# A change to a kernel

A Trainium2 kernel in raw Bass. Each change is traced through the code before it is run; then its result is given, and at the end why.

## The inputs

The reference program's inputs, by name, type and shape:

~~~text
x: float32 [8, 256, 1024]
itok_B_0_2: int32 [8]
itok_B_0_23: int32 [8]
L0_cond_W: float32 [1024, 1024]
L0_cond_lora_A: float32 [5, 1024, 32]
L0_cond_lora_B_w: float32 [1024, 32]
L1_cond_W: float32 [1024, 1024]
L1_cond_b: float32 [1024]
L1_cond_lora_As: float32 [32, 1024, 16]
L1_cond_lora_Bs: float32 [32, 16, 1024]
~~~

## The kernel

This version passes the check below. Parts that the changes do not touch are left out, as marked.

~~~python
from contextlib import ExitStack
import concourse.bass as bass
from concourse import mybir
F32 = mybir.dt.float32
F32R = mybir.dt.float32r
I32 = mybir.dt.int32
ALU = mybir.AluOpType
COPY = mybir.ActivationFunctionType.Copy
P = 128
LORA0_SCALE = 16 / 32
LORA1_SCALE = 32 / 16
def two_layer_lora_kernel(nc, x, label0, slot1, w0, a0, b0w, w1, bias, a1, b1, out):
    B, S, D = x.shape
    NL, _, R0 = a0.shape
    NS, _, R1 = a1.shape
    KT = D // P
    ST = S // P
    CH = S
    PAIRS = D // CH
    G1 = B * R1
    NC = D + G1
    BLK = NC // 3
    H = D // 2
    UB = 48
    ONE = UB
    assert (S, D, R0, R1, B) == (256, 1024, 32, 16, 8)
    base = (nc.sbuf_base + 31) // 32 * 32
    HK = KT // 2
    V_HI, V_LO = 0, KT * NC * 4
    R_HI, R_LO = 2 * KT * NC * 4, 3 * KT * NC * 4
    LHS_HI = 4 * KT * NC * 4
    GR = P // 32
    RUN = CH // GR
    SLOT = KT * CH * 4
    LHS_LO = LHS_HI + 2 * SLOT
    RAW = LHS_LO + 2 * SLOT
    B0_ST = RAW + 2 * SLOT
    B0_RAW = B0_ST + KT * P * 4
    EYE = B0_RAW + KT * R0 * 4
    U_SUM = EYE + P * 4
    P_HI = U_SUM + 3 * S * 4
    P_LO = P_HI + D * 4
    Y = P_LO + D * 4
    SMALL = Y + 4 * H * 4
    OP = HK * H * 4
    def at(name, shape, dt, offset):
        size = 4
        for n in shape[1:]:
            size *= n
        assert base + offset + size <= nc.sbuf_usable_end
        return nc.alloc_sbuf_tensor_at(name, shape, dt, offset=base + offset)
    v_hi = at("v_hi", [P, KT, NC], F32R, V_HI)
    v_lo = at("v_lo", [P, KT, NC], F32R, V_LO)
    eye = at("eye", [P, P], F32, EYE)
# ... lines 55 to 59 left out
    b0a1_all = at("b0a1_all", [R0, G1], F32, SMALL + 320)
    w1_flat = at("w1_flat", [P, KT * NC], F32, V_LO)
    w1_raw = w1_flat[:, 0:KT * D].rearrange("p (ob i) -> p ob i", i=CH)
    a1_raw = w1_flat[:, KT * D:KT * NC].rearrange("p (t b r) -> p t b r", t=KT, b=B)
    eye_w1 = at("eye_w1", [P, KT, 32], F32, P_HI)
    eye_w0 = at("eye_w0", [P, KT, GR, RUN], F32, Y)
    r_hi = at("r_hi", [P, KT, NC], F32R, R_HI)
    r_lo = at("r_lo", [P, KT, NC], F32R, R_LO)
    lhs_hi = at("lhs_hi", [P, 2, KT, CH], F32R, LHS_HI)
    lhs_lo = at("lhs_lo", [P, 2, KT, CH], F32R, LHS_LO)
    raw = at("raw", [P, 2, KT * CH], F32, RAW)
    b0_st = at("b0_st", [P, KT, P], F32R, B0_ST)
    b0_raw = at("b0_raw", [P, KT, R0], F32, B0_RAW)
    t1_sum = at("t1_sum", [P, HK, H], F32, Y)
# ... lines 74 to 92 left out
    b1_raw = at("b1_raw", [P, D], F32, P_LO)
# ... lines 94 to 97 left out
    with ExitStack() as ctx:
        bank = [ctx.enter_context(nc.psum_tensor(f"bank{n}", [P, 512], F32)) for n in range(8)]
        def sem(name):
            return ctx.enter_context(nc.semaphore(name))
        index_in = sem("index_in")
        b0_in = sem("b0_in")
        w1_in = [sem(f"w1_in{c}") for c in range(3)]
        w0_in = [sem(f"w0_in{g}") for g in range(4)]
        a1_in = sem("a1_in")
        raw_in = [sem(f"raw_in{s}") for s in range(2)]
        bias_in = sem("bias_in")
        a0_in = sem("a0_in")
        b1_in = sem("b1_in")
        y_out = [sem(f"y_out{n}") for n in range(4)]
        index_steps = sem("index_steps")
        eye_steps = sem("eye_steps")
        b0_zero = sem("b0_zero")
        b0_hi_made = sem("b0_hi_made")
        b0_lo_made = sem("b0_lo_made")
        eye_w1_steps = sem("eye_w1_steps")
        eye_w0_steps = sem("eye_w0_steps")
        w1_eyed = sem("w1_eyed")
        w0_eyed = sem("w0_eyed")
        w1_turned = sem("w1_turned")
        r_hi_made = sem("r_hi_made")
        r_lo_made = sem("r_lo_made")
        w0_hi_made = sem("w0_hi_made")
        w0_lo_made = sem("w0_lo_made")
        v_done = sem("v_done")
        v_hi_made = sem("v_hi_made")
# ... lines 128 to 145 left out
        b1_zeroed = sem("b1_zeroed")
# ... lines 147 to 173 left out
        V_ORDER = [(0, 0), (0, 1), (1, 0), (1, 1), (0, 2), (1, 2)]
        V_FIRST = [(0, 0), (1, 0), (0, 1), (1, 1), (0, 2), (1, 2)]
        V_BANK = {(e, c): bank[3 * e + c] for e, c in V_ORDER}
        Q_BANK = [bank[3], bank[4], bank[2]]
        BANK_A, BANK_B, BANK_C, BANK_D, BANK_E, U_BANK = bank[:6]
        TURN_BANK = [bank[6], bank[7]]
        V_ALL = 6 * PAIRS
        R_ORDER = [(c, k) for c in range(3) for k in range(KT)]
        R_COLS = [slice(BLK * c, min(BLK * c + BLK, D)) for c in range(3)]
        A1_MADE = 2 * KT + 1
        R_BANK = [bank[(6, 7, 2, 5)[n % 4] if n < 2 * KT else 6 + n % 2] for n in range(3 * KT)]
        def r_count(c, k):
            return KT * c + k + 1 + (c == 2)
        def v_place(n):
            return V_FIRST[n] if n < 6 else V_ORDER[n % 6]
        C11, C12, C21, C22 = range(4)
        def quarter(t, g):
            return t[:, 0, HK * (g % 2):HK * (g % 2) + HK, P * (g // 2):P * (g // 2) + P]
        def v_part(t, r, c, kk):
            k = HK * r + 2 * kk
            return t[:, k:k + 2, H * c:H * c + H]
        @block.sync
        def _(sp):
            w0_v = w0.rearrange("(p t) (g c q) -> p t g c q", t=KT, g=GR, c=PAIRS)
            raw_w0 = raw[:, :, :].rearrange("p s (t g q) -> p s t g q", t=KT, g=GR)
            def load_w0_part(k):
                for t in (2 * k, 2 * k + 1):
                    sp.dma_start(raw_w0[:, 0, t, :, :], w0_v[:, t, :, 0, :]).then_inc(w0_in[k], 16)
            def load_w0(c):
                for g in range(GR):
                    sp.dma_start(raw_w0[:, c % 2, :, g, :], w0_v[:, :, g, c, :]).then_inc(raw_in[c % 2], 16)
            def load_w1(c):
                rows = R_COLS[c]
                for g in range(GR):
                    src = w1[rows, CH * g:CH * g + CH].rearrange("(ob ol) i -> ol ob i", ol=32)
                    sp.dma_start(w1_raw[32 * g:32 * g + 32, rows.start // 32:rows.stop // 32, :],
                                 src).then_inc(w1_in[c], 16)
            load_w0_part(0)
            sp.dma_start(index[0:1, 0:B], label0.rearrange("(o b) -> o b", o=1)).then_inc(index_in, 16)
            sp.dma_start(index[0:1, B:2 * B], slot1.rearrange("(o b) -> o b", o=1)).then_inc(index_in, 16)
            load_w1(0)
            for k in range(1, 4):
                load_w0_part(k)
            load_w1(1)
            load_w1(2)
            sp.wait_ge(index_steps, 4)
            for b in range(B):
                which = sp.value_load(index_ok[0:1, B + b:B + b + 1], min_val=0, max_val=NS - 1)
                src = a1[bass.DynSlice(which, 1), :, :].rearrange("o (p t) r -> p (o t) r", p=P)
                sp.dma_start(a1_raw[:, :, b, :], src).then_inc(a1_in, 16)
            load_w0(1)
            sp.dma_start(b0_raw[:, :, :], b0w.rearrange("(p t) r -> p t r", p=P)).then_inc(b0_in, 16)
            for c in range(2, PAIRS):
                sp.wait_ge(w0_lo_made, 4 * (c - 1))
                load_w0(c)
            def load_x(b):
                for g in range(GR):
                    src = x[bass.DynSlice(b, 1), :, CH * g:CH * g + CH].rearrange("o (sb sl) i -> sl (o sb) i", sl=32)
                    sp.dma_start(raw[32 * g:32 * g + 32, 0, :].rearrange("p (sb i) -> p sb i", i=CH),
                                 src).then_inc(raw_in[0], 16)
            def load_a0(b):
                lab = sp.value_load(index_ok[0:1, bass.DynSlice(b, 1)], min_val=0, max_val=NL - 1)
                for g in range(GR):
                    src = a0[bass.DynSlice(lab, 1), CH * g:CH * g + CH, :].rearrange(
                        "o (c r e) k -> r (o c) (e k)", c=PAIRS, e=2)
                    sp.dma_start(a0_raw[32 * g:32 * g + 32, :, :].rearrange("p (c e) k -> p c (e k)", e=2),
                                 src).then_inc(a0_in, 16)
            def load_b1(b):
                which = sp.value_load(index_ok[0:1, bass.DynSlice(b + B, 1)], min_val=0, max_val=NS - 1)
                src = b1[bass.DynSlice(which, 1), :, :].rearrange("o r n -> (o r) n")
                sp.dma_start(b1_raw[96:96 + R1, :], src).then_inc(b1_in, 16)
            sp.wait_ge(b0_lo_made, 1)
            load_a0(0)
            sp.wait_ge(b1_zeroed, 1)
            sp.dma_start(b1_raw[96 + R1:97 + R1, :], bias.rearrange("(o n) -> o n", o=1)).then_inc(bias_in, 16)
            load_b1(0)
            sp.wait_ge(w0_lo_made, 12)
            load_x(0)
            sp.wait_ge(x_turned, 4)
            load_x(1)
            def store(b, n):
                sp.wait_ge(c_made[n], b + 1)
                dst = out[bass.DynSlice(b, 1), P * (n // 2):P * (n // 2) + P, H * (n % 2):H * (n % 2) + H]
                sp.dma_start(dst.rearrange("o p n -> (o p) n"), y[:, n, :]).then_inc(y_out[n], 16)
            def next_adapters(b):
                sp.wait_ge(ac_a0l_made, b + 1)
                load_a0(b + 1)
                sp.wait_ge(b1_lo_made, b + 1)
                load_b1(b + 1)
            def next_x(b):
                sp.wait_ge(xt_made, 4 * b + 4)
                load_x(b + 2)
            def batch(b):
                next_adapters(b)
                next_x(b)
                for n in (C11, C22, C12, C21):
                    store(b, n)
# ... lines 271 to 281 left out
            for n in range(4):
                sp.wait_ge(y_out[n], 16 * B)
        @block.gpsimd
        def _(pool):
            nc.gpsimd.memset(eye[:, :], 0.0).then_inc(eye_steps, 1)
            pool.wait_ge(eye_steps, 1)
            nc.gpsimd.affine_select(out=eye[:, :], in_=eye[:, :], compare_op=ALU.not_equal, fill=1.0, base=0,
                                    pattern=[[-1, P]], channel_multiplier=1).then_inc(eye_steps, 1)
            pool.wait_ge(eye_steps, 2)
            def make_eye_w0(c, tiles, count):
                there = eye_w0[:, tiles, :, :]
                nc.gpsimd.memset(there, 0.0).then_inc(eye_w0_steps, 1)
                pool.wait_ge(eye_w0_steps, count + 1)
                nc.gpsimd.affine_select(out=there, in_=there, compare_op=ALU.not_equal, fill=1.0,
                                        base=tiles.start - RUN * c, pattern=[[1, tiles.stop - tiles.start],
                                                                             [-CH, GR], [-1, RUN]],
                                        channel_multiplier=KT).then_inc(eye_w0_steps, 1)
            def add_eye_w0(c, tiles):
                cols = slice(CH * tiles.start, CH * tiles.stop)
                there = raw[:, c % 2, cols]
                eyes = eye_w0[:, tiles, :, :].rearrange("p t g q -> p (t g q)")
                nc.gpsimd.tensor_tensor(there, there, eyes, ALU.add).then_inc(w0_eyed, 1)
            def part(k):
                return slice(2 * k, 2 * k + 2)
            def add_eye_w1(c, parts):
                pool.wait_ge(w1_in[c], 64)
                for n, (g, first, last) in parts:
                    if n:
                        pool.wait_ge(w1_eyed, n)
                    rows = slice(32 * g, 32 * g + 32)
                    start = D * 2 * g + (CH + 32) * first
                    there = w1_flat[rows, start:start + (CH + 32) * (last - first)].rearrange(
                        "p (k w) -> p k w", w=CH + 32)[:, :, 0:32]
                    nc.gpsimd.tensor_tensor(there, there, eye_w1[rows, first:last, :], ALU.add).then_inc(w1_eyed, 1)
            def w0_lo_pool(k):
                pool.wait_ge(w0_hi_made, k + 1)
                nc.gpsimd.tensor_tensor(lhs_lo[:, 0, part(k), :].rearrange("p t (e i) -> p t e i", e=2),
                                        raw[:, 0, 2 * CH * k:2 * CH * k + 2 * CH].rearrange("p (t i e) -> p t e i",
                                                                                            t=2, e=2),
                                        lhs_hi[:, 0, part(k), :].rearrange("p t (e i) -> p t e i",
                                                                           e=2).bitcast(F32),
                                        ALU.subtract).then_inc(w0_lo_made, 1)
            make_eye_w0(0, part(0), 0)
            nc.gpsimd.memset(eye_w1[:, :, :], 0.0).then_inc(eye_w1_steps, 1)
            for g in range(GR):
                pool.wait_ge(eye_w1_steps, g + 1)
                nc.gpsimd.affine_select(out=eye_w1[:, :, :], in_=eye_w1[:, :, :], compare_op=ALU.not_equal, fill=1.0,
                                        base=-32 * g, pattern=[[0, KT], [-1, 32]],
                                        channel_multiplier=1).then_inc(eye_w1_steps, 1)
            pool.wait_ge(w0_in[0], 32)
            pool.wait_ge(eye_w0_steps, 2)
            add_eye_w0(0, part(0))
            for k in range(1, 4):
                make_eye_w0(0, part(k), 2 * k)
            w0_lo_pool(0)
            pool.wait_ge(eye_w1_steps, 5)
            pool.wait_ge(w0_lo_made, 1)
            add_eye_w1(0, [(0, (0, 0, 8)), (1, (1, 0, 4))])
            pool.wait_ge(w1_eyed, 2)
            pool.wait_ge(eye_w0_steps, 8)
            for k in range(1, 4):
                pool.wait_ge(w0_in[k], 32)
                add_eye_w0(0, part(k))
                if k > 1:
                    w0_lo_pool(k - 1)
            w0_lo_pool(3)
            pool.wait_ge(w0_lo_made, 4)
            add_eye_w1(1, [(2, (1, 4, 8)), (3, (2, 0, 8))])
            add_eye_w1(2, [(4, (3, 0, 8))])
            pool.wait_ge(w1_eyed, 5)
            nc.gpsimd.memset(b0_st[:, :, :].bitcast(F32), 0.0).then_inc(b0_zero, 1)
            pool.wait_ge(b0_zero, 1)
            nc.gpsimd.memset(b1_raw[96:128, :], 0.0).then_inc(b1_zeroed, 1)
            pool.wait_ge(b1_zeroed, 1)
            for c in range(1, PAIRS):
                pool.wait_ge(w0_eyed, 3 + c)
                make_eye_w0(c, slice(0, KT), 6 + 2 * c)
                pool.wait_ge(eye_w0_steps, 8 + 2 * c)
                pool.wait_ge(raw_in[c % 2], 64 * (1 + (c == 3)))
                add_eye_w0(c, slice(0, KT))
            pool.wait_ge(w0_eyed, 7)
            def difference(step, total, new, old, kk, made):
                if step:
                    pool.wait_ge(made, 3 * kk + step)
                one, part, op = ((v_part(v_hi, *new, kk).bitcast(F32), v_part(v_hi, *old, kk), ALU.subtract),
                                 (total, v_part(v_lo, *old, kk), ALU.subtract),
                                 (total, v_part(v_lo, *new, kk), ALU.add))[step]
                nc.gpsimd.tensor_tensor(total, one, part.bitcast(F32), op).then_inc(made, 1)
            def t1_step(n):
                kk, step = divmod(n, 3)
                pool.wait_ge(v_lo_made, 12)
                difference(step, t1_sum[:, 2 * kk:2 * kk + 2, :], (0, 1), (0, 0), kk, t1_steps)
            def t3_step(n):
                kk, step = divmod(n, 3)
                pool.wait_ge(v_lo_made, 18 + 6 * kk)
                difference(step, t3_sum[kk][:, :, :], (1, 1), (0, 1), kk, t3_steps)
# ... lines 378 to 381 left out
            def adapter_columns(b):
                cols = bass.DynSlice(b * R1 + D, R1)
                nc.gpsimd.tensor_copy(ac[:, :, R0:UB], v_hi[:, :, cols].bitcast(F32)).then_inc(ac_c_made, 1)
                nc.gpsimd.tensor_copy(ac[:, :, 64 + R0:64 + UB], v_lo[:, :, cols].bitcast(F32)).then_inc(ac_c_made, 1)
            def b0a1_columns(b):
                nc.gpsimd.tensor_copy(b0a1[:, :], b0a1_all[:, bass.DynSlice(b * R1, R1)]).then_inc(ac_c_made, 1)
            def sums(b):
                def total(j, one, other, op):
                    nc.gpsimd.tensor_tensor(s_sum[:, j, :, :], one, other, op).then_inc(s_sum_made, 1)
                pool.wait_ge(xt_made, 4 * b)
                total(0, xt[:, 2, :, :], xt[:, 3, :, :], ALU.add)
                pool.wait_ge(s_sum_made, 4 * b - 3)
                total(1, s_sum[:, 0, :, :], xt[:, 0, :, :], ALU.subtract)
                total(2, xt[:, 0, :, :], xt[:, 2, :, :], ALU.subtract)
                pool.wait_ge(s_sum_made, 4 * b - 2)
                total(3, xt[:, 1, :, :], s_sum[:, 1, :, :], ALU.subtract)
# ... lines 398 to 400 left out
            pool.wait_ge(q_done, 3)
            nc.gpsimd.memset(ac[:, :, :].bitcast(F32), 0.0).then_inc(ac_zeroed, 1)
            pool.wait_ge(v_lo_made, V_ALL)
            pool.wait_ge(ac_zeroed, 1)
            adapter_columns(0)
            pool.wait_ge(ac_c_made, 2)
            nc.gpsimd.memset(u_st[32:64, :].bitcast(F32), 1.0).then_inc(u_zeroed, 1)
            pool.wait_ge(u_zeroed, 1)
            nc.gpsimd.memset(u_st[96:128, :].bitcast(F32), 0.0).then_inc(u_zeroed, 1)
            pool.wait_ge(u_zeroed, 2)
            pool.wait_ge(q_made, 3)
            nc.gpsimd.tensor_copy(b0a1_all[:, :], q[:, D:NC]).then_inc(b0a1_all_made, 1)
            pool.wait_ge(b0a1_all_made, 1)
            b0a1_columns(0)
# ... lines 415 to 421 left out
            def batch(b):
                pool.wait_ge(u_done, b + 1)
                adapter_columns(b + 1)
                pool.wait_ge(corr_done, b + 1)
                b0a1_columns(b + 1)
                for j in range(4):
                    pool.wait_ge(s_lo_made[j], b)
                sums(b + 1)
# ... lines 430 to 432 left out
        def _(act):
            def copy(out_ap, in_ap, made, scale=1.0):
                nc.scalar.activation(out_ap, in_ap, COPY, scale=scale).then_inc(made, 1)
            def w0_hi(c, g):
                act.wait_ge(w0_eyed, g + 1 if c == 0 else c + 4)
                copy(lhs_hi[:, c % 2, 2 * g:2 * g + 2, :].rearrange("p t (e i) -> p t e i", e=2),
                     raw[:, c % 2, 2 * CH * g:2 * CH * g + 2 * CH].rearrange("p (t i e) -> p t e i", t=2, e=2),
                     w0_hi_made)
            for n, (c, k) in enumerate(R_ORDER):
                if c == 0 and k % 2 == 0:
                    w0_hi(0, k // 2)
                if n == 2 * KT:
                    act.wait_ge(a1_in, 16 * B)
                    copy(r_hi[:, :, D:NC], a1_raw.rearrange("p t b r -> p t (b r)"), r_hi_made,
                         LORA1_SCALE)
                act.wait_ge(w1_turned, n + 1)
                cols = R_COLS[c]
                copy(r_hi[:, k, cols], R_BANK[n][:, 0:cols.stop - cols.start], r_hi_made)
            act.wait_ge(b0_in, 16)
            act.wait_ge(b0_zero, 1)
            copy(b0_st[:, :, 0:R0], b0_raw[:, :, :], b0_hi_made)
            act.wait_ge(raw_in[1], 64)
            for g in range(4):
                w0_hi(1, g)
            for n in range(V_ALL):
                e, c = v_place(n)
                it = 2 * (n // 6) + e
                act.wait_ge(v_done, n + 1)
                copy(v_hi[:, it, BLK * c:BLK * c + BLK], V_BANK[e, c][:, 0:BLK], v_hi_made)
                if n % 6 == 5 and n // 6 + 2 < PAIRS:
                    pair = n // 6 + 2
                    act.wait_ge(raw_in[pair % 2], 64 * (1 + pair % 2))
                    for g in range(4):
                        w0_hi(pair, g)
                if n == 6 * 3 - 1:
                    for g in range(4):
# ... lines 469 to 471 left out
            def t_high(j, kk, total):
                copy(t_hi[:, j, 2 * kk:2 * kk + 2, :], total, t_hi_made[j])
            def a0_high(b):
                act.wait_ge(a0_in, 64 * b + 64)
                copy(ac[:, :, 0:R0], a0_raw[:, :, :], ac_a0h_made)
            def b1_high(b):
                act.wait_ge(b1_in, 16 * b + 16)
                copy(p_hi[32:64, :], b1_raw[96:128, :], b1_hi_made)
                copy(p_hi[96:128, :], b1_raw[96:128, :], b1_hi_made)
            def a_high(b, g):
                act.wait_ge(xt_made, 4 * b - 3 + g)
                copy(quarter(lhs_hi, g), xt[:, g, :, :], a_hi_made[g])
            def s_high(b, j):
                act.wait_ge(s_sum_made, 4 * b - 3 + j)
                copy(s_hi[:, j, :, :], s_sum[:, j, :, :], s_hi_made[j])
# ... lines 487 to 566 left out
        def _(dve):
            def tt(out_ap, one, other, op, made):
                nc.vector.tensor_tensor(out_ap, one, other, op).then_inc(made, 1)
            def w0_lo(c, g):
                dve.wait_ge(w0_hi_made, 4 * c + g + 1)
                part = lhs_lo[:, c % 2, 2 * g:2 * g + 2, :].rearrange("p t (e i) -> p t e i", e=2)
                hi = lhs_hi[:, c % 2, 2 * g:2 * g + 2, :].rearrange("p t (e i) -> p t e i", e=2).bitcast(F32)
                tt(part, raw[:, c % 2, 2 * CH * g:2 * CH * g + 2 * CH].rearrange("p (t i e) -> p t e i", t=2, e=2),
                   hi, ALU.subtract, w0_lo_made)
            def adapter_numbers():
                dve.wait_ge(index_in, 32)
                nc.vector.tensor_copy(index_f[:, :], index[:, :]).then_inc(index_steps, 1)
                dve.wait_ge(index_steps, 1)
                for n, (lo, hi) in ((NL, (0, B)), (NS, (B, 2 * B))):
                    last = nc.vector.tensor_scalar(index_wrap[:, lo:hi], index_f[:, lo:hi], 0.0, float(n),
                                                   ALU.is_lt, ALU.mult)
                last.then_inc(index_steps, 1)
                dve.wait_ge(index_steps, 2)
                tt(index_f[:, :], index_f[:, :], index_wrap[:, :], ALU.add, index_steps)
                dve.wait_ge(index_steps, 3)
                for n, (lo, hi) in ((NL, (0, B)), (NS, (B, 2 * B))):
                    last = nc.vector.tensor_scalar(index_ok[:, lo:hi], index_f[:, lo:hi], 0.0, float(n - 1),
                                                   ALU.max, ALU.min)
                last.then_inc(index_steps, 1)
            def turn_w1(n):
                c, k = R_ORDER[n]
                cols = R_COLS[c]
                if k == 0:
                    dve.wait_ge(w1_in[c], 64)
                    dve.wait_ge(w1_eyed, (2, 4, 5)[c])
                before = [m for m in range(n) if R_BANK[m] is R_BANK[n]]
                if before:
                    dve.wait_ge(r_lo_made, r_count(*R_ORDER[before[-1]]))
                src = w1_raw[:, cols.start // 32:cols.stop // 32, :].rearrange("p ob (r k) -> p k ob r", k=KT)[:, k]
                nc.vector.transpose(
                    R_BANK[n][:, 0:cols.stop - cols.start].rearrange("p (ob ol) -> p ob ol",
                                                                            ol=32).bitcast(I32),
                    src.bitcast(I32)).then_inc(w1_turned, 1)
            adapter_numbers()
            turn_w1(0)
            for n, (c, k) in enumerate(R_ORDER):
                if n == 2 * KT:
                    dve.wait_ge(r_hi_made, A1_MADE)
                    nc.vector.scalar_tensor_tensor(out=r_lo[:, :, D:NC],
                                                   in0=a1_raw.rearrange("p t b r -> p t (b r)"),
                                                   scalar=LORA1_SCALE, in1=r_hi[:, :, D:NC].bitcast(F32),
# ... lines 613 to 615 left out
                dve.wait_ge(r_hi_made, r_count(c, k))
                cols = R_COLS[c]
                tt(r_lo[:, k, cols], R_BANK[n][:, 0:cols.stop - cols.start], r_hi[:, k, cols].bitcast(F32),
                   ALU.subtract, r_lo_made)
            dve.wait_ge(b0_hi_made, 1)
            tt(b0_st[:, :, 64:64 + R0], b0_raw[:, :, :], b0_st[:, :, 0:R0].bitcast(F32), ALU.subtract, b0_lo_made)
            for g in range(4):
                w0_lo(1, g)
            def turn_x(g, turned, made):
                rows = raw[:, 0, D * (g // 2):D * (g // 2) + D].rearrange("p (sb c r e) -> p sb c e r", sb=GR, c=PAIRS,
                                                                       e=2)
                for half in range(2):
                    c = 2 * (g % 2) + half
                    last = nc.vector.transpose(
                        turned[:, 2 * half:2 * half + 2, :].rearrange("p e (sb s) -> p sb e s", sb=GR).bitcast(I32),
                        rows[:, :, c, :, :].bitcast(I32))
                last.then_inc(made, 1)
            def t2_step(n):
                kk, step = divmod(n, 2)
                total = t2_sum[:, 2 * kk:2 * kk + 2, :]
                if step == 0:
                    dve.wait_ge(t1_steps, 3 * kk + 3)
                    dve.wait_ge(v_lo_made, 18 + 6 * kk)
                    tt(total, v_part(v_hi, 1, 1, kk).bitcast(F32), t1_sum[:, 2 * kk:2 * kk + 2, :], ALU.subtract,
                       t2_steps)
                else:
                    dve.wait_ge(t2_steps, 2 * kk + 1)
                    tt(total, total, v_part(v_lo, 1, 1, kk).bitcast(F32), ALU.add, t2_steps)
            def t4_step(n):
                kk, step = divmod(n, 2)
                total = t4_sum[:, 2 * kk:2 * kk + 2, :]
                if step == 0:
                    dve.wait_ge(t2_steps, 2 * kk + 2)
                    tt(total, v_part(v_hi, 1, 0, kk).bitcast(F32), t2_sum[:, 2 * kk:2 * kk + 2, :], ALU.subtract,
                       t4_steps)
                else:
                    dve.wait_ge(t4_steps, 2 * kk + 1)
                    tt(total, total, v_part(v_lo, 1, 0, kk).bitcast(F32), ALU.add, t4_steps)
            for n in range(V_ALL):
# ... lines 655 to 657 left out
                v_block = v_hi[:, it, BLK * c:BLK * c + BLK].bitcast(F32)
                tt(v_lo[:, it, BLK * c:BLK * c + BLK], V_BANK[e, c][:, 0:BLK], v_block, ALU.subtract, v_lo_made)
                if n == 19 or n == 20:
                    t2_step(n - 19)
                if n % 6 == 5 and n // 6 + 2 < PAIRS:
                    for g in range(4):
                        w0_lo(n // 6 + 2, g)
                if n == 6 * 3 - 1:
                    turn_banks = [TURN_BANK[g][:, :].rearrange("p (t s) -> p t s", t=HK) for g in range(2)]
                    dve.wait_ge(raw_in[0], 128)
                    turn_x(0, turn_banks[0], x_turned)
                    for g in range(4):
                        if g < 3:
# ... lines 671 to 673 left out
                        dve.wait_ge(a_hi_made[g], 1)
                        tt(quarter(lhs_lo, g), TURN_BANK[g % 2][:, :].rearrange("p (t s) -> p t s", t=HK),
                           quarter(lhs_hi, g).bitcast(F32), ALU.subtract, a_lo_made[g])
            def t_low(j, kk, total):
                dve.wait_ge(t_hi_made[j], kk + 1)
                tt(t_lo[:, j, 2 * kk:2 * kk + 2, :], total, t_hi[:, j, 2 * kk:2 * kk + 2, :].bitcast(F32),
                   ALU.subtract, t_lo_made[j])
            def a0_low(b):
                dve.wait_ge(ac_a0h_made, b + 1)
                tt(ac[:, :, 64:64 + R0], a0_raw[:, :, :], ac[:, :, 0:R0].bitcast(F32), ALU.subtract, ac_a0l_made)
            def b1_low(b):
                dve.wait_ge(b1_hi_made, 2 * b + 2)
                tt(p_lo[32:64, :], b1_raw[96:128, :], p_hi[96:128, :].bitcast(F32), ALU.subtract, b1_lo_made)
            def a_low(b, g):
                dve.wait_ge(a_hi_made[g], b + 1)
                tt(quarter(lhs_lo, g), xt[:, g, :, :], quarter(lhs_hi, g).bitcast(F32), ALU.subtract, a_lo_made[g])
            def s_low(b, j):
                dve.wait_ge(s_hi_made[j], b)
                tt(s_lo[:, j, :, :], s_sum[:, j, :, :], s_hi[:, j, :, :].bitcast(F32), ALU.subtract, s_lo_made[j])
            def turn_next(b, quarters):
                dve.wait_ge(raw_in[0], 64 * b + 128)
                for g in quarters:
                    dve.wait_ge(a_lo_made[g], b)
                    turn_x(g, xt[:, g, :, :], xt_made)
            def u_total(b):
                dve.wait_ge(u_part_made, b + 1)
                tt(u_sum[:, :], U_BANK[0:64, 0:S], u_part[:, :], ALU.add, u_sum_made)
            def h_and_low(b):
                dve.wait_ge(corr_done, b + 1)
                tt(u_sum[32:UB, :], BANK_E[32:UB, 0:S], u_sum[32:UB, :], ALU.add, h_made)
                dve.wait_ge(u_hi_made, b + 1)
                tt(u_st[64:64 + UB, :], u_sum[0:UB, :], u_st[0:UB, :].bitcast(F32), ALU.subtract, u_lo_made)
# ... lines 706 to 709 left out
            for c in range(3):
                dve.wait_ge(q_part_made, c + 1)
                nc.vector.scalar_tensor_tensor(out=q[:, BLK * c:BLK * c + BLK], in0=Q_BANK[c][0:R0, 0:BLK],
                                               scalar=LORA0_SCALE, in1=q_part[:, BLK * c:BLK * c + BLK],
                                               op0=ALU.mult, op1=ALU.add).then_inc(q_made, 1)
            a0_low(0)
            turn_next(1, range(2))
# ... lines 717 to 735 left out
            dve.wait_ge(c_done[C12], 1)
            nc.vector.tensor_copy(y[:, C12, :], BANK_B[:, :]).then_inc(c_made[C12], 1)
            for j in (1, 0, 2, 3):
                s_low(1, j)
            dve.wait_ge(c_done[C22], 1)
            nc.vector.tensor_copy(y[:, C22, :], BANK_D[:, :]).then_inc(c_made[C22], 1)
            a_low(1, 2)
            def batch(b, final):
# ... lines 744 to 772 left out
                def quarter_out(n, ps, other):
                    dve.wait_ge(c_done[n], b + 1)
                    dve.wait_ge(y_out[n], 16 * b)
                    tt(y[:, n, :], ps[:, :], other[:, :], ALU.add, c_made[n])
# ... lines 777 to 788 left out
        def _(pe):
            def mm(ps, lhsT, rhs, start, stop, more=False):
                return nc.tensor.matmul(ps, lhsT, rhs, start=start, stop=stop, skip_group_check=more)
            def chunk_products(parts, slot, cols, k, rhs_cols):
                hi = lhs_hi[:, slot, k, cols]
                lo = lhs_lo[:, slot, k, cols]
                for ps, rc in zip(parts, rhs_cols):
                    mm(ps, hi, r_hi[:, k, rc], k == 0, False)
                    mm(ps, hi, r_lo[:, k, rc], False, False)
                return [mm(ps, lo, r_hi[:, k, rc], False, k == KT - 1) for ps, rc in zip(parts, rhs_cols)]
            def warm_up(turns):
                for n in range(turns):
                    nc.tensor.transpose(bank[4][:, P * (n % 4):P * (n % 4) + P], eye[:, :], eye[:, :])
            blk = [slice(BLK * c, BLK * c + BLK) for c in range(3)]
            pair_cols = [slice(P * e, P * e + P) for e in range(2)]
            pe.wait_ge(eye_steps, 2)
            warm_up(40)
            for c in range(3):
                if c == 2:
                    pe.wait_ge(r_lo_made, A1_MADE)
                for k in range(KT):
                    pe.wait_ge(r_lo_made, r_count(c, k))
                    if c == 0 and k % 2 == 0:
                        pe.wait_ge(w0_lo_made, k // 2 + 1)
                    for e in range(2):
                        done = chunk_products([V_BANK[e, c][:, 0:BLK]], 0, pair_cols[e], k, blk[c:c + 1])
                        if k == KT - 1:
                            done[0].then_inc(v_done, 1)
            for pair in range(1, PAIRS):
                pe.wait_ge(w0_lo_made, 4 * pair + 4)
                for cs, e in (((0, 1), 0), ((0, 1), 1), ((2,), 0), ((2,), 1)):
                    before = V_FIRST if pair == 1 else V_ORDER
                    pe.wait_ge(v_lo_made, 6 * (pair - 1) + max(before.index((e, c)) for c in cs) + 1)
                    for k in range(KT):
                        done = chunk_products([V_BANK[e, c][:, 0:BLK] for c in cs], pair % 2, pair_cols[e], k,
                                              [blk[c] for c in cs])
                    for d in done:
                        d.then_inc(v_done, 1)
            pe.wait_ge(b0_lo_made, 1)
            for c in range(3):
                pe.wait_ge(v_lo_made, 6 * (PAIRS - 1) + (3, 4, 5)[c])
                for k in range(KT):
                    mm(Q_BANK[c][:, 0:BLK], b0_st[:, k, :], r_hi[:, k, blk[c]], k == 0, False)
                    last = mm(Q_BANK[c][:, 0:BLK], b0_st[:, k, :], r_lo[:, k, blk[c]], False, k == KT - 1)
                last.then_inc(q_done, 1)
            halves = [slice(0, H), slice(H, D)]
            def u_product():
                for k in range(KT):
                    mm(U_BANK[:, 0:S], ac[:, k, :], lhs_hi[:, 0, k, :], k == 0, False)
                    done = mm(U_BANK[:, 0:S], ac[:, k, :], lhs_lo[:, 0, k, :], False, k == KT - 1)
                done.then_inc(u_done, 1)
            def corr():
                mm(BANK_E[32:UB, 0:S], b0a1[:, :], u_sum[0:R0, :], True, True).then_inc(corr_done, 1)
            def low_rank(ps, t, h, done, start=False, on_top=False):
                rows = slice(P * t, P * t + P)
                mm(ps[:, :], u_st[0:64, rows], p_lo[0:64, halves[h]], start, False, on_top)
                mm(ps[:, :], u_st[:, rows], p_hi[:, halves[h]], False, True, on_top).then_inc(done, 1)
            def plain(t, ks):
                for k in ks:
                    hi = lhs_hi[:, 0, k, P * t:P * t + P]
                    lo = lhs_lo[:, 0, k, P * t:P * t + P]
                    for h in range(2):
                        mm(bank[2 * t + h][:, :], hi, v_hi[:, k, halves[h]], k == 0, False)
                        mm(bank[2 * t + h][:, :], hi, v_lo[:, k, halves[h]], False, False)
                    for h in range(2):
                        mm(bank[2 * t + h][:, :], lo, v_hi[:, k, halves[h]], False, False)
# ... lines 855 to 877 left out
            def product(ps, left, right, start, done=None):
                for k in range(HK):
                    (a_h, a_l), (b_h, b_l) = left(k), right(k)
                    mm(ps[:, :], a_h, b_h, start and k == 0, False, not start)
                    mm(ps[:, :], a_h, b_l, False, False, not start)
                    last = mm(ps[:, :], a_l, b_h, False, k == HK - 1, not start)
                if done is not None:
                    last.then_inc(done, 1)
            def a_of(g):
                def left(k):
                    kt, rows = HK * (g % 2) + k, slice(P * (g // 2), P * (g // 2) + P)
                    return lhs_hi[:, 0, kt, rows], lhs_lo[:, 0, kt, rows]
                return left
            def s_of(j):
                return lambda k: (s_hi[:, j - 1, k, :], s_lo[:, j - 1, k, :])
            def b_of(r, c):
                return lambda k: (v_hi[:, HK * r + k, halves[c]], v_lo[:, HK * r + k, halves[c]])
            def t_of(j):
                return lambda k: (t_hi[:, j - 1, k, :], t_lo[:, j - 1, k, :])
# ... lines 897 to 944 left out
_INS = ["x", "itok_B_0_2", "itok_B_0_23", "L0_cond_W", "L0_cond_lora_A", "L0_cond_lora_B_w",
        "L1_cond_W", "L1_cond_b", "L1_cond_lora_As", "L1_cond_lora_Bs"]
def kernel(**inputs):
# ... lines 948 to 954 left out
    for name in _INS:
        a = _np.ascontiguousarray(inputs[name])
        arrays[f"in_{name}"] = a
        args.append(nc.dram_tensor(f"in_{name}", a.shape, _mybir.dt.from_np(a.dtype), kind="ExternalInput").ap())
    out = nc.dram_tensor("out", inputs["x"].shape, _mybir.dt.float32, kind="ExternalOutput").ap()
# ... lines 960 to 963 left out
~~~

## The check

Each version is built for the chip and then run in the instruction-level simulator with its race detector on. The run must end, and the outputs must be finite and agree with the reference within bounds. A version can fail by a data race, a semaphore race, a deadlock, NaN or inf, wrong values, a read of memory that it has not written, or a refusal by the build. The simulator fills memory that was never written with NaN and refuses most reads of bytes that still belong to an earlier tile. The race detector takes semaphore waits and drains, with what follows from them, as order. Queue order serves between TensorE's matmuls and transposes, except in the row-tile case below; on another engine it does not order a compute instruction's write after an earlier compute instruction's read, whatever the distance. It also counts as data races, when nothing orders them, two engines on one PSUM bank and 32-partition quadrant, reads included; two matmuls from different row tiles of one tiling mode into one bank and quadrant; and two Pool instructions in which different Q7 cores both read or both write the same 16 partitions, the cores being counted from each operand's start partition. A wait on an engine's compute instruction covers its earlier compute instructions. Most reads of SBUF or PSUM bytes last written under another tensor's name are refused, padding included.

## Change 1, to the kernel above

~~~diff
--- before.py
+++ after.py
@@ -61,7 +61,6 @@
     w1_flat = at("w1_flat", [P, KT * NC], F32, V_LO)
     w1_raw = w1_flat[:, 0:KT * D].rearrange("p (ob i) -> p ob i", i=CH)
     a1_raw = w1_flat[:, KT * D:KT * NC].rearrange("p (t b r) -> p t b r", t=KT, b=B)
-    eye_w1 = at("eye_w1", [P, KT, 32], F32, P_HI)
     eye_w0 = at("eye_w0", [P, KT, GR, RUN], F32, Y)
     r_hi = at("r_hi", [P, KT, NC], F32R, R_HI)
     r_lo = at("r_lo", [P, KT, NC], F32R, R_LO)
@@ -102,9 +101,9 @@
         index_in = sem("index_in")
         b0_in = sem("b0_in")
         w1_in = [sem(f"w1_in{c}") for c in range(3)]
-        w0_in = [sem(f"w0_in{g}") for g in range(4)]
+        w0_in = [[sem(f"w0_in{slot}{g}") for g in range(4)] for slot in range(2)]
         a1_in = sem("a1_in")
-        raw_in = [sem(f"raw_in{s}") for s in range(2)]
+        x_in = sem("x_in")
         bias_in = sem("bias_in")
         a0_in = sem("a0_in")
         b1_in = sem("b1_in")
@@ -114,8 +113,9 @@
         b0_zero = sem("b0_zero")
         b0_hi_made = sem("b0_hi_made")
         b0_lo_made = sem("b0_lo_made")
-        eye_w1_steps = sem("eye_w1_steps")
+        w1_half_eyed = sem("w1_half_eyed")
         eye_w0_steps = sem("eye_w0_steps")
+        eye_w0_zeroed = sem("eye_w0_zeroed")
         w1_eyed = sem("w1_eyed")
         w0_eyed = sem("w0_eyed")
         w1_turned = sem("w1_turned")
@@ -196,24 +196,21 @@
         def _(sp):
             w0_v = w0.rearrange("(p t) (g c q) -> p t g c q", t=KT, g=GR, c=PAIRS)
             raw_w0 = raw[:, :, :].rearrange("p s (t g q) -> p s t g q", t=KT, g=GR)
-            def load_w0_part(k):
-                for t in (2 * k, 2 * k + 1):
-                    sp.dma_start(raw_w0[:, 0, t, :, :], w0_v[:, t, :, 0, :]).then_inc(w0_in[k], 16)
-            def load_w0(c):
-                for g in range(GR):
-                    sp.dma_start(raw_w0[:, c % 2, :, g, :], w0_v[:, :, g, c, :]).then_inc(raw_in[c % 2], 16)
+            def load_w0(c, parts):
+                for k in parts:
+                    for t in (2 * k, 2 * k + 1):
+                        sp.dma_start(raw_w0[:, c % 2, t, :, :], w0_v[:, t, :, c, :]).then_inc(w0_in[c % 2][k], 16)
             def load_w1(c):
                 rows = R_COLS[c]
                 for g in range(GR):
                     src = w1[rows, CH * g:CH * g + CH].rearrange("(ob ol) i -> ol ob i", ol=32)
                     sp.dma_start(w1_raw[32 * g:32 * g + 32, rows.start // 32:rows.stop // 32, :],
                                  src).then_inc(w1_in[c], 16)
-            load_w0_part(0)
+            load_w0(0, [0])
             sp.dma_start(index[0:1, 0:B], label0.rearrange("(o b) -> o b", o=1)).then_inc(index_in, 16)
             sp.dma_start(index[0:1, B:2 * B], slot1.rearrange("(o b) -> o b", o=1)).then_inc(index_in, 16)
             load_w1(0)
-            for k in range(1, 4):
-                load_w0_part(k)
+            load_w0(0, range(1, 4))
             load_w1(1)
             load_w1(2)
             sp.wait_ge(index_steps, 4)
@@ -221,16 +218,16 @@
                 which = sp.value_load(index_ok[0:1, B + b:B + b + 1], min_val=0, max_val=NS - 1)
                 src = a1[bass.DynSlice(which, 1), :, :].rearrange("o (p t) r -> p (o t) r", p=P)
                 sp.dma_start(a1_raw[:, :, b, :], src).then_inc(a1_in, 16)
-            load_w0(1)
+            load_w0(1, range(4))
             sp.dma_start(b0_raw[:, :, :], b0w.rearrange("(p t) r -> p t r", p=P)).then_inc(b0_in, 16)
             for c in range(2, PAIRS):
                 sp.wait_ge(w0_lo_made, 4 * (c - 1))
-                load_w0(c)
+                load_w0(c, range(4))
             def load_x(b):
                 for g in range(GR):
                     src = x[bass.DynSlice(b, 1), :, CH * g:CH * g + CH].rearrange("o (sb sl) i -> sl (o sb) i", sl=32)
                     sp.dma_start(raw[32 * g:32 * g + 32, 0, :].rearrange("p (sb i) -> p sb i", i=CH),
-                                 src).then_inc(raw_in[0], 16)
+                                 src).then_inc(x_in, 16)
             def load_a0(b):
                 lab = sp.value_load(index_ok[0:1, bass.DynSlice(b, 1)], min_val=0, max_val=NL - 1)
                 for g in range(GR):
@@ -288,31 +285,19 @@
             nc.gpsimd.affine_select(out=eye[:, :], in_=eye[:, :], compare_op=ALU.not_equal, fill=1.0, base=0,
                                     pattern=[[-1, P]], channel_multiplier=1).then_inc(eye_steps, 1)
             pool.wait_ge(eye_steps, 2)
-            def make_eye_w0(c, tiles, count):
+            def make_eye_w0(c, tiles):
                 there = eye_w0[:, tiles, :, :]
-                nc.gpsimd.memset(there, 0.0).then_inc(eye_w0_steps, 1)
-                pool.wait_ge(eye_w0_steps, count + 1)
                 nc.gpsimd.affine_select(out=there, in_=there, compare_op=ALU.not_equal, fill=1.0,
                                         base=tiles.start - RUN * c, pattern=[[1, tiles.stop - tiles.start],
                                                                              [-CH, GR], [-1, RUN]],
                                         channel_multiplier=KT).then_inc(eye_w0_steps, 1)
-            def add_eye_w0(c, tiles):
-                cols = slice(CH * tiles.start, CH * tiles.stop)
-                there = raw[:, c % 2, cols]
-                eyes = eye_w0[:, tiles, :, :].rearrange("p t g q -> p (t g q)")
-                nc.gpsimd.tensor_tensor(there, there, eyes, ALU.add).then_inc(w0_eyed, 1)
             def part(k):
                 return slice(2 * k, 2 * k + 2)
-            def add_eye_w1(c, parts):
-                pool.wait_ge(w1_in[c], 64)
-                for n, (g, first, last) in parts:
-                    if n:
-                        pool.wait_ge(w1_eyed, n)
-                    rows = slice(32 * g, 32 * g + 32)
-                    start = D * 2 * g + (CH + 32) * first
-                    there = w1_flat[rows, start:start + (CH + 32) * (last - first)].rearrange(
-                        "p (k w) -> p k w", w=CH + 32)[:, :, 0:32]
-                    nc.gpsimd.tensor_tensor(there, there, eye_w1[rows, first:last, :], ALU.add).then_inc(w1_eyed, 1)
+            def add_eye_w0(c, k):
+                pool.wait_ge(w0_in[c % 2][k], 32 * (c // 2 + 1))
+                there = raw[:, c % 2, 2 * CH * k:2 * CH * k + 2 * CH]
+                nc.gpsimd.tensor_tensor(there, there, eye_w0[:, part(k), :, :].rearrange("p t g q -> p (t g q)"),
+                                        ALU.add).then_inc(w0_eyed, 1)
             def w0_lo_pool(k):
                 pool.wait_ge(w0_hi_made, k + 1)
                 nc.gpsimd.tensor_tensor(lhs_lo[:, 0, part(k), :].rearrange("p t (e i) -> p t e i", e=2),
@@ -321,45 +306,34 @@
                                         lhs_hi[:, 0, part(k), :].rearrange("p t (e i) -> p t e i",
                                                                            e=2).bitcast(F32),
                                         ALU.subtract).then_inc(w0_lo_made, 1)
-            make_eye_w0(0, part(0), 0)
-            nc.gpsimd.memset(eye_w1[:, :, :], 0.0).then_inc(eye_w1_steps, 1)
-            for g in range(GR):
-                pool.wait_ge(eye_w1_steps, g + 1)
-                nc.gpsimd.affine_select(out=eye_w1[:, :, :], in_=eye_w1[:, :, :], compare_op=ALU.not_equal, fill=1.0,
-                                        base=-32 * g, pattern=[[0, KT], [-1, 32]],
-                                        channel_multiplier=1).then_inc(eye_w1_steps, 1)
-            pool.wait_ge(w0_in[0], 32)
-            pool.wait_ge(eye_w0_steps, 2)
-            add_eye_w0(0, part(0))
+            pool.wait_ge(eye_w0_zeroed, 1)
+            make_eye_w0(0, part(0))
+            pool.wait_ge(eye_w0_steps, 1)
+            add_eye_w0(0, 0)
             for k in range(1, 4):
-                make_eye_w0(0, part(k), 2 * k)
+                make_eye_w0(0, part(k))
             w0_lo_pool(0)
-            pool.wait_ge(eye_w1_steps, 5)
-            pool.wait_ge(w0_lo_made, 1)
-            add_eye_w1(0, [(0, (0, 0, 8)), (1, (1, 0, 4))])
-            pool.wait_ge(w1_eyed, 2)
-            pool.wait_ge(eye_w0_steps, 8)
+            pool.wait_ge(eye_w0_steps, 4)
             for k in range(1, 4):
-                pool.wait_ge(w0_in[k], 32)
-                add_eye_w0(0, part(k))
+                add_eye_w0(0, k)
                 if k > 1:
                     w0_lo_pool(k - 1)
             w0_lo_pool(3)
-            pool.wait_ge(w0_lo_made, 4)
-            add_eye_w1(1, [(2, (1, 4, 8)), (3, (2, 0, 8))])
-            add_eye_w1(2, [(4, (3, 0, 8))])
-            pool.wait_ge(w1_eyed, 5)
-            nc.gpsimd.memset(b0_st[:, :, :].bitcast(F32), 0.0).then_inc(b0_zero, 1)
-            pool.wait_ge(b0_zero, 1)
-            nc.gpsimd.memset(b1_raw[96:128, :], 0.0).then_inc(b1_zeroed, 1)
-            pool.wait_ge(b1_zeroed, 1)
             for c in range(1, PAIRS):
-                pool.wait_ge(w0_eyed, 3 + c)
-                make_eye_w0(c, slice(0, KT), 6 + 2 * c)
-                pool.wait_ge(eye_w0_steps, 8 + 2 * c)
-                pool.wait_ge(raw_in[c % 2], 64 * (1 + (c == 3)))
-                add_eye_w0(c, slice(0, KT))
-            pool.wait_ge(w0_eyed, 7)
+                pool.wait_ge(w0_eyed, 4 * c)
+                nc.gpsimd.memset(eye_w0[:, :, :, :], 0.0).then_inc(eye_w0_zeroed, 1)
+                pool.wait_ge(eye_w0_zeroed, c + 1)
+                make_eye_w0(c, slice(0, KT))
+                pool.wait_ge(eye_w0_steps, 4 + c)
+                for k in range(4):
+                    add_eye_w0(c, k)
+                if c == 1:
+                    nc.gpsimd.memset(b0_st[:, :, :].bitcast(F32), 0.0).then_inc(b0_zero, 1)
+                    pool.wait_ge(b0_zero, 1)
+                    pool.wait_ge(w0_eyed, 8)
+                    nc.gpsimd.memset(b1_raw[96:128, :], 0.0).then_inc(b1_zeroed, 1)
+                    pool.wait_ge(b1_zeroed, 1)
+            pool.wait_ge(w0_eyed, 16)
             def difference(step, total, new, old, kk, made):
                 if step:
                     pool.wait_ge(made, 3 * kk + step)
@@ -434,7 +408,7 @@
             def copy(out_ap, in_ap, made, scale=1.0):
                 nc.scalar.activation(out_ap, in_ap, COPY, scale=scale).then_inc(made, 1)
             def w0_hi(c, g):
-                act.wait_ge(w0_eyed, g + 1 if c == 0 else c + 4)
+                act.wait_ge(w0_eyed, 4 * c + g + 1)
                 copy(lhs_hi[:, c % 2, 2 * g:2 * g + 2, :].rearrange("p t (e i) -> p t e i", e=2),
                      raw[:, c % 2, 2 * CH * g:2 * CH * g + 2 * CH].rearrange("p (t i e) -> p t e i", t=2, e=2),
                      w0_hi_made)
@@ -448,12 +422,11 @@
                 act.wait_ge(w1_turned, n + 1)
                 cols = R_COLS[c]
                 copy(r_hi[:, k, cols], R_BANK[n][:, 0:cols.stop - cols.start], r_hi_made)
+            for g in range(4):
+                w0_hi(1, g)
             act.wait_ge(b0_in, 16)
             act.wait_ge(b0_zero, 1)
             copy(b0_st[:, :, 0:R0], b0_raw[:, :, :], b0_hi_made)
-            act.wait_ge(raw_in[1], 64)
-            for g in range(4):
-                w0_hi(1, g)
             for n in range(V_ALL):
                 e, c = v_place(n)
                 it = 2 * (n // 6) + e
@@ -461,7 +434,6 @@
                 copy(v_hi[:, it, BLK * c:BLK * c + BLK], V_BANK[e, c][:, 0:BLK], v_hi_made)
                 if n % 6 == 5 and n // 6 + 2 < PAIRS:
                     pair = n // 6 + 2
-                    act.wait_ge(raw_in[pair % 2], 64 * (1 + pair % 2))
                     for g in range(4):
                         w0_hi(pair, g)
                 if n == 6 * 3 - 1:
@@ -588,12 +560,24 @@
                     last = nc.vector.tensor_scalar(index_ok[:, lo:hi], index_f[:, lo:hi], 0.0, float(n - 1),
                                                    ALU.max, ALU.min)
                 last.then_inc(index_steps, 1)
+            def add_eye_w1(c):
+                parts = [[(0, 0, 8), (1, 0, 4)], [(1, 4, 8), (2, 0, 8)], [(3, 0, 8)]][c]
+                for n, (g, first, last) in enumerate(parts):
+                    rows = slice(32 * g, 32 * g + 32)
+                    start = D * 2 * g + (CH + 32) * first
+                    there = w1_flat[rows, start:start + (CH + 32) * (last - first)].rearrange(
+                        "p (k w) -> p k w", w=CH + 32)[:, :, 0:32]
+                    tt(there, there, eye[rows, rows].unsqueeze(1).to_broadcast([32, last - first, 32]), ALU.add,
+                       w1_eyed if n == len(parts) - 1 else w1_half_eyed)
             def turn_w1(n):
                 c, k = R_ORDER[n]
                 cols = R_COLS[c]
                 if k == 0:
                     dve.wait_ge(w1_in[c], 64)
-                    dve.wait_ge(w1_eyed, (2, 4, 5)[c])
+                    add_eye_w1(c)
+                    dve.wait_ge(w1_eyed, c + 1)
+                    if c < 2:
+                        dve.wait_ge(w1_half_eyed, c + 1)
                 before = [m for m in range(n) if R_BANK[m] is R_BANK[n]]
                 if before:
                     dve.wait_ge(r_lo_made, r_count(*R_ORDER[before[-1]]))
@@ -602,7 +586,9 @@
                     R_BANK[n][:, 0:cols.stop - cols.start].rearrange("p (ob ol) -> p ob ol",
                                                                             ol=32).bitcast(I32),
                     src.bitcast(I32)).then_inc(w1_turned, 1)
+            nc.vector.memset(eye_w0[:, :, :, :], 0.0).then_inc(eye_w0_zeroed, 1)
             adapter_numbers()
+            dve.wait_ge(eye_steps, 2)
             turn_w1(0)
             for n, (c, k) in enumerate(R_ORDER):
                 if n == 2 * KT:
@@ -617,10 +603,10 @@
                 cols = R_COLS[c]
                 tt(r_lo[:, k, cols], R_BANK[n][:, 0:cols.stop - cols.start], r_hi[:, k, cols].bitcast(F32),
                    ALU.subtract, r_lo_made)
+            for g in range(4):
+                w0_lo(1, g)
             dve.wait_ge(b0_hi_made, 1)
             tt(b0_st[:, :, 64:64 + R0], b0_raw[:, :, :], b0_st[:, :, 0:R0].bitcast(F32), ALU.subtract, b0_lo_made)
-            for g in range(4):
-                w0_lo(1, g)
             def turn_x(g, turned, made):
                 rows = raw[:, 0, D * (g // 2):D * (g // 2) + D].rearrange("p (sb c r e) -> p sb c e r", sb=GR, c=PAIRS,
                                                                        e=2)
@@ -664,7 +650,7 @@
                         w0_lo(n // 6 + 2, g)
                 if n == 6 * 3 - 1:
                     turn_banks = [TURN_BANK[g][:, :].rearrange("p (t s) -> p t s", t=HK) for g in range(2)]
-                    dve.wait_ge(raw_in[0], 128)
+                    dve.wait_ge(x_in, 64)
                     turn_x(0, turn_banks[0], x_turned)
                     for g in range(4):
                         if g < 3:
@@ -691,7 +677,7 @@
                 dve.wait_ge(s_hi_made[j], b)
                 tt(s_lo[:, j, :, :], s_sum[:, j, :, :], s_hi[:, j, :, :].bitcast(F32), ALU.subtract, s_lo_made[j])
             def turn_next(b, quarters):
-                dve.wait_ge(raw_in[0], 64 * b + 128)
+                dve.wait_ge(x_in, 64 * b + 64)
                 for g in quarters:
                     dve.wait_ge(a_lo_made[g], b)
                     turn_x(g, xt[:, g, :, :], xt_made)
@@ -802,7 +788,7 @@
             blk = [slice(BLK * c, BLK * c + BLK) for c in range(3)]
             pair_cols = [slice(P * e, P * e + P) for e in range(2)]
             pe.wait_ge(eye_steps, 2)
-            warm_up(40)
+            warm_up(66)
             for c in range(3):
                 if c == 2:
                     pe.wait_ge(r_lo_made, A1_MADE)
@@ -815,11 +801,12 @@
                         if k == KT - 1:
                             done[0].then_inc(v_done, 1)
             for pair in range(1, PAIRS):
-                pe.wait_ge(w0_lo_made, 4 * pair + 4)
                 for cs, e in (((0, 1), 0), ((0, 1), 1), ((2,), 0), ((2,), 1)):
                     before = V_FIRST if pair == 1 else V_ORDER
                     pe.wait_ge(v_lo_made, 6 * (pair - 1) + max(before.index((e, c)) for c in cs) + 1)
                     for k in range(KT):
+                        if cs[0] == 0 and e == 0 and k % 2 == 0:
+                            pe.wait_ge(w0_lo_made, 4 * pair + k // 2 + 1)
                         done = chunk_products([V_BANK[e, c][:, 0:BLK] for c in cs], pair % 2, pair_cols[e], k,
                                               [blk[c] for c in cs])
                     for d in done:
~~~

### Trace

1. Hunks in order.
   - The `eye_w1` tensor (P_HI) is removed.
   - `w0_in` becomes a 2x4 grid and `raw_in` becomes `x_in`. `w1_half_eyed` and `eye_w0_zeroed` are new; `eye_w1_steps` is gone.
   - SP: one `load_w0(c, parts)` replaces two loaders, and x counts on `x_in`.
   - Pool: the W1 identity is removed, the W0 identity is added in quarters, and the memsets of `b0_st` and `b1_raw` move.
   - ACT: `w0_hi` waits for `4*c+g+1`, pair 1 goes before the b0 copy, and the raw waits are removed.
   - DVE: new `add_eye_w1`, the memset of `eye_w0`, w0_lo(1) moved before the b0 low part, and `x_in` waits.
   - PE: 66 warm-up transposes, and the `w0_lo_made` wait moves inside the k loop.

2. Load shapes. `raw_w0[:, c % 2, t, :, :]` is [128, 4, 64] and `w0_v[:, t, :, c, :]` is [128, 4, 64], since 1024 = 4 x 4 x 64. The old loader put (t, g, q) at the same place, so the layout is equal. Parts 0..3 cover t = 0..7.

3. `w0_in` counts. Each part has two DMAs, so 32 per load. `32 * (c // 2 + 1)` gives 32, 32, 64, 64 for c = 0..3. Could increments of c=2 help meet the wait for 32? `load_w0(2)` is issued after `w0_lo_made` 4, and those Pool subtractions follow Pool's own waits for 32. Slot 1 is gated the same way by `w0_lo_made` 8. Each wait sees one set of increments, and 64 needs everything landed.

4. Is `w0_lo_made` 4 only Pool's four? DVE's first increment, w0_lo(1,0), needs `w0_hi_made` 5, which needs `w0_eyed` 5. That add is issued after Pool's `wait_ge(eye_w0_zeroed, 2)`, on a memset placed behind w0_lo_pool(3). A wait on a compute instruction covers earlier compute instructions of its engine, so count 4 comes before count 5. Each w0_lo also follows ACT's read of the same quarter through `w0_hi_made`; overwriting raw slot 0 is therefore ordered against both readers. Slot 1 at count 8 and x at count 12 follow the same chain.

5. `eye_w0` by hand. DVE's memset gives zeroed = 1 and Pool waits for 1. Selects of parts 0, 1, 2, 3 make `eye_w0_steps` 1..4; the add of part 0 waits for 1, the rest for 4. At c=1: wait `w0_eyed` 4 (reads over), memset, zeroed 2, select, steps 5 = 4+1. At c=3: eyed 12, zeroed 4, steps 7. The final wait is 16. The Pool increments of `eye_w0_zeroed` come after Pool waited for DVE's, so no wait has two sources. Selects of parts 1..3 touch other bytes than add(0,0) reads. The tensor takes 8*4*64*4 = 8192 bytes, exactly OP, as `t1_sum` at the same address does; `t1_sum` is written only after `w0_eyed` 16.

6. Pool's core mapping. Operands starting at partition 0 give core j its own 16 partitions. The odd one among the changed Pool instructions is `b1_raw[96:128, :]`, where the counted cores differ. Before it stand `wait_ge(b0_zero, 1)`, covering earlier Pool work, and `wait_ge(w0_eyed, 8)`; behind it stands `wait_ge(b1_zeroed, 1)`. It is isolated on both sides. The Trainium skill's GPSIMD Engine Reference says consecutive Pool instructions are no barrier between cores, and these waits supply one.

7. The removed `eye_w1` waits ordered W1 adds, now on DVE. Column check: the diagonal sits at 2048g + 288k + ol. For c=0, g=0 ends at 2048, and g=1, k 0..3 ends at 2048+864+32 = 2944, below 3072, where chunk 1 begins. For c=1: from 2048+1152 = 3200, and g=2 ends at 4096+2016+32 = 6144. For c=2: 6144 to 8192, clear of `a1_raw`. Each part stays in its own chunk's landed columns (`w1_in[c]` 64), so it writes nothing that earlier transposes read or that DMAs in flight fill.

8. Does DVE order its add before its transposes? The VectorE page warns that the DRAIN does not make a same-engine read-after-write safe. `wait_ge(w1_eyed, c + 1)` and, for c < 2, `w1_half_eyed` c+1 stand between. Counts: eyed 1, 2, 3; half 1, 2. Closed.

9. Operand legality of that add. `eye[rows, rows]` is a 32x32 diagonal block, so an identity, repeated by a zero step. Both SBUF inputs and the output start at 32g, hence one quadrant, and the VectorE hang case does not arise. `eye` is written by Pool under that name and `dve.wait_ge(eye_steps, 2)` precedes `turn_w1(0)`. PE only reads it alongside. Later `v_lo` writes over `w1_flat` come from DVE after the waits on both adds and after `v_done`.

10. ACT. `w0_hi` counts: c=0: 1..4; c=1: 5..8; c=3: 13..16, matching Pool's one increment per quarter. The removed `raw_in` waits are implied, as each add waited for its DMA. `lhs_hi` slot reuse still follows `v_done` 6 or 12. The b0 copy waits `b0_zero`, now after the c=1 adds.

11. Can this circle? Pool c=1 needs `load_w0(1)`, which SP issues after `index_steps` 4 with no wait on Pool. ACT pair 1 needs those adds, DVE w0_lo(1) needs ACT, `b0_hi_made` needs Pool's memset, which needs nothing from ACT's b0 copy. `load_w0(3)` needs count 8, available by then. At the start, Pool waits on DVE's first instruction, and DVE needs only index DMAs, `eye_steps` and W1. No cycle.

12. PE. For `cs[0] == 0 and e == 0`, k = 0, 2, 4, 6 wait for 4p+1..4p+4; k covers tiles 2g and 2g+1 of quarter g. The other three groups come after, so they are covered. Bank reuse is still held by `v_lo_made`. The warm-up writes only bank 4, which belongs to V (1,1); the matmuls there are TensorE as well and follow in queue order, and `start` at k=0 overwrites.

13. x counts: load_x(0) gives 64, matching `wait_ge(x_in, 64)`. load_x(1) follows `x_turned` 4, and turn_next(1) wants 128. Later batches add 64 each. Each old value minus the 64 of c=2 matches.

14. `b1_raw` zeroing is later but ends before `w0_eyed` 9; SP waits `b1_zeroed` before bias and b1 loads. P_HI loses a writer; a reader of `p_hi` could not have relied on bytes written as `eye_w1`. The lines placing other overlays are left out.

15. Weighing. No fault is found. The riskiest new access is the in-place W1 add on DVE read by the next transposes, closed by `dve.wait_ge(w1_eyed, c + 1)` with the half count. The second is the shared `w0_lo_made`, closed by the `eye_w0_zeroed` wait. The forecast is a pass, with small doubt over the broadcast view and unseen overlays.

Verdict before the run: it passes the check (chance of passing: 90 in 100).

### Result

The version passed the check.

## Why change 1 passed

A near version failed with a semaphore race:

~~~text
SemaphoreRace: SP (I-230) increments semaphore 105:w0_in0 from 32 to 48 and is not ordered after Pool (I-565)'s wait for it >= 32, which can be met by SP (I-95) (incremented it to 16), SP (I-96) (incremented it to 32) and also by SP (I-96) (incremented it to 32) and this update: on hardware the wait may pass after either.
~~~

From that version to this one:

~~~diff
--- before.py
+++ after.py
@@ -102,5 +102,5 @@
         b0_in = sem("b0_in")
         w1_in = [sem(f"w1_in{c}") for c in range(3)]
-        w0_in = [sem(f"w0_in{g}") for g in range(4)]
+        w0_in = [[sem(f"w0_in{slot}{g}") for g in range(4)] for slot in range(2)]
         a1_in = sem("a1_in")
         x_in = sem("x_in")
@@ -200,5 +200,5 @@
                 for k in parts:
                     for t in (2 * k, 2 * k + 1):
-                        sp.dma_start(raw_w0[:, c % 2, t, :, :], w0_v[:, t, :, c, :]).then_inc(w0_in[k], 16)
+                        sp.dma_start(raw_w0[:, c % 2, t, :, :], w0_v[:, t, :, c, :]).then_inc(w0_in[c % 2][k], 16)
             def load_w1(c):
                 rows = R_COLS[c]
@@ -295,5 +295,5 @@
                 return slice(2 * k, 2 * k + 2)
             def add_eye_w0(c, k):
-                pool.wait_ge(w0_in[k], 32 * (c + 1))
+                pool.wait_ge(w0_in[c % 2][k], 32 * (c // 2 + 1))
                 there = raw[:, c % 2, 2 * CH * k:2 * CH * k + 2 * CH]
                 nc.gpsimd.tensor_tensor(there, there, eye_w0[:, part(k), :, :].rearrange("p t g q -> p (t g q)"),
~~~

The easiest place to break is the count of W0 loads. SP issues `load_w0(1, range(4))` after waiting only for `index_steps` 4, so nothing holds those DMAs until Pool has passed its c=0 waits for 32. The near version put both loads on one `w0_in[k]`. Its message names SP (I-230) raising `w0_in0` from 32 to 48, unordered after Pool (I-565)'s wait for 32. I-230 is likely the first DMA of `load_w0(1, ...)` for part 0.

The deciding rule is behind the message: an increment that a wait does not count must be ordered after that wait or after the increments that it counts. The Trainium skill's DMA page gives the chip's reason: with two DMAs in flight on one semaphore, early engine completions of the later can fill the count of the earlier.

Here `.then_inc(w0_in[c % 2][k], 16)` gives each slot its own semaphores, and the wait becomes `32 * (c // 2 + 1)`. In slot 0, c=2 follows SP's wait for `w0_lo_made` 4, reached by Pool subtractions issued after Pool's waits for 32. In slot 1, c=3 follows `w0_lo_made` 8, which depends through ACT's high parts on Pool's c=1 adds. So every reuse of a semaphore is ordered after the wait for its previous load.

The trace in hindsight. The forecast was right. Step 3 decided it: it counted 32, 32, 64, 64 and asked whether c=2 could help meet the wait for 32, closing that by `w0_lo_made` 4 for slot 0 and 8 for slot 1. Step 11 noted that `load_w0(1)` has no wait on Pool, the fact that sank the near version, but did not tie it to the split of `w0_in`; step 15 ranked the W1 add higher. The clean run settles, for the simulator, the doubts about the broadcast view of `eye` and the overlays. Step 14 rested partly on left-out lines for what shares P_HI.

To carry over. When DMA loads into alternating buffers share completion semaphores, check that each later load's increment is ordered after the consumer's wait for the earlier load, or after the increments that this wait counts; if one is ordered after neither, give each buffer its own semaphore and recount the thresholds.
